# A change to a kernel

A Trainium2 kernel in raw Bass. Each change is traced through the code before it is run; then its result is given, and at the end why.

## The inputs

From the reference program:

~~~python
kernel_name = 'mk_cond_seq_d4_seqx_r8_38a781'
~~~

The reference program's inputs, by name, type and shape:

~~~text
x: float32 [32, 128, 144]
cond_1152: float32 [32, 144]
L0_cond_w_adaln: float32 [144, 864]
L0_cond_b_adaln: float32 [864]
L0_cond_w_qkv: float32 [144, 432]
L0_cond_b_qkv: float32 [432]
L0_cond_w_proj: float32 [144, 144]
L0_cond_b_proj: float32 [144]
L0_cond_w_gate: float32 [144, 4]
L0_cond_w1: float32 [4, 144, 576]
L0_cond_b1: float32 [4, 576]
L0_cond_w2: float32 [4, 576, 144]
L0_cond_b2: float32 [4, 144]
L1_cond_W_qkv: float32 [144, 432]
L1_cond_b_qkv: float32 [432]
L1_cond_W_proj: float32 [144, 144]
L1_cond_b_proj: float32 [144]
L1_cond_W_fc1: float32 [144, 576]
L1_cond_b_fc1: float32 [576]
L1_cond_W_fc2: float32 [576, 144]
L1_cond_b_fc2: float32 [144]
L1_cond_W_ada: float32 [144, 864]
L1_cond_b_ada: float32 [864]
L2_cond_g1: float32 [1]
L2_cond_g2: float32 [1]
L2_cond_qkv_w: float32 [432, 144]
L2_cond_qkv_b: float32 [432]
L2_cond_qg: float32 [1]
L2_cond_kg: float32 [1]
L2_cond_proj_w: float32 [144, 144]
L2_cond_proj_b: float32 [144]
L2_cond_fc1_w: float32 [576, 144]
L2_cond_fc1_b: float32 [576]
L2_cond_fc2_w: float32 [144, 576]
L2_cond_fc2_b: float32 [144]
L2_cond_ada_w: float32 [864, 144]
L2_cond_ada_b: float32 [864]
L3_cond_qkv_w: float32 [144, 432]
L3_cond_qkv_b: float32 [432]
L3_cond_proj_w: float32 [144, 144]
L3_cond_proj_b: float32 [144]
L3_cond_fc1_w: float32 [144, 576]
L3_cond_fc1_b: float32 [576]
L3_cond_fc2_w: float32 [576, 144]
L3_cond_fc2_b: float32 [144]
L3_cond_ada_w: float32 [144, 864]
L3_cond_ada_b: float32 [864]
~~~

## The kernel

This version passes the check below. Parts that the changes do not touch are left out, as marked.

~~~python
import math
from contextlib import ExitStack
from functools import partial
import concourse.bass as bass
from concourse import mybir
F32 = mybir.dt.float32
F32R = mybir.dt.float32r
BF16 = mybir.dt.bfloat16
I32 = mybir.dt.int32
ALU = mybir.AluOpType
ACT = mybir.ActivationFunctionType
AX = mybir.AxisListType
# ... lines 13 to 17 left out
G = 4
# ... lines 19 to 35 left out
CR = 64
# ... lines 37 to 44 left out
UNITS = 8
# ... lines 46 to 57 left out
ORDER = norm_order()
NTH = {k: i for i, k in enumerate(ORDER)}
# ... lines 60 to 82 left out
def build(nc, io):
    ctx = ExitStack()
    with ctx:
# ... lines 86 to 202 left out
        q_vw, q_vr, q_mask = sem("q_vw"), sem("q_vr"), sem("q_mask")
# ... lines 204 to 209 left out
        a_si, a_gt, a_ht, a_p1, a_qt = sem("a_si"), sem("a_gt"), sem("a_ht"), sem("a_p1"), sem("a_qt")
# ... lines 211 to 213 left out
        d_mv, d_hm, d_hr, d_rep = sem("d_mv"), sem("d_hm"), sem("d_hr"), sem("d_rep")
        d_r1, d_sm, d_mt, d_rec = sem("d_r1"), sem("d_sm"), sem("d_mt"), sem("d_rec")
# ... lines 216 to 219 left out
        g_x, g_ew, g_ox, d_xn = sem("g_x"), sem("g_ew"), sem("g_ox"), sem("d_xn")
# ... lines 221 to 253 left out
        def _(sp):
# ... lines 255 to 332 left out
            def write_parts(l, n):
                p = n % 2
                if n >= 2:
                    for s in range(2):
                        sp.wait_ge(q_r[(n - 2) % 3][s], fetched(n - 2))
                for m in range(3):
                    sp.wait_ge(a_p1, CR + 3 * n + m + 1)
                    sp.wait_ge(g_p2, CR + 3 * n + m + 1)
                    sp.wait_ge(g_p3, CR + 3 * n + m + 1)
                    for side in range(2):
                        a = max(0, QK_DIMS * m - D * side)
                        b = min(D, QK_DIMS * (m + 1) - D * side)
                        if a >= b:
                            continue
                        r0 = H * (a + D * side) - QK_ROWS * m
                        src = parts[r0:r0 + H * (b - a), m]
                        if l < 3:
                            sp.dma_start(qk_scr[p, side, :, a:b].rearrange("a d h t -> (d h) a t"), src).then_inc(q_w, 16)
                            continue
                        for part in range(3):
                            sp.dma_start(tok_scr[p, side, :, :, part, a:b].rearrange("c b d h w -> (d h) (c b) w"),
                                         src[:, part].rearrange("r (a w) -> r a w", w=32)).then_inc(q_w, 16)
            def read_parts(l, n):
                p, r = n % 2, n % 3
                if 1 <= n < 3:
                    sp.wait_ge(d_mod, CR + L)
                    sp.wait_ge(s_mod, CR + L)
                if n >= 3:
                    sp.wait_ge(s_st, CR + 8 * (n - 2))
                    sp.wait_ge(s_sm, CR + 8 * (n - 2))
                if n == 26:
                    sp.wait_ge(s_v, CR + 2 * 26)
                if n in (8, 10):
                    sp.wait_ge(d_hg, CR + NT * (1 if n == 8 else 8))
                sp.wait_ge(q_w, written(n))
                for s in range(2):
                    for side, runs in enumerate(RUNS):
                        row = 64 * s
                        for first, many in runs:
                            if l < 3:
                                src = qk_scr[p, side, first:first + many, :, 8 * s:8 * s + 8].rearrange("a d h t -> (a d) (h t)")
                                dst = qk[row:row + many * D, side, r].rearrange("r h t -> r (h t)")
                            else:
                                src = tok_scr[p, side, 2 * s:2 * s + 2, :, first:first + many] \
                                    .rearrange("c b a d h w -> (a d) (c b) (h w)")
                                dst = qk[row:row + many * D, side, r]
                            sp.dma_start(dst, src).then_inc(q_r[r][s], 16)
                            row += many * D
# ... lines 381 to 385 left out
            def masks_in():
                sp.wait_ge(s_st, CR + 8 * 24)
                sp.wait_ge(s_sm, CR + 8 * 24)
                for r in range(3):
                    for s in range(2):
                        for side in range(2):
                            row = 64 * s + KS
                            sp.dma_start(qk[row:row + TB, side, r].rearrange("r h t -> r (h t)")
                                         .rearrange("r (x t) -> r x t", t=T),
                                         maskb[:, side, :].unsqueeze(1).to_broadcast([TB, 8 * G, T])) \
                                .then_inc(q_mask, 16)
            def attention(l):
                n0, m0 = 8 * l, 16 * l
                if l == 0:
                    write_parts(0, 0)
                    read_parts(0, 0)
                    for i in range(L):
                        save_gates(i)
                    write_parts(0, 1)
                    read_parts(0, 1)
                    sp.wait_ge(q_gs[0], 16)
                    load_gates(0)
                    sp.dma_start(X[:, 4 * G:B, :], xv[:, 4 * G:B, :]).then_inc(q_x4, 16)
                    for i in range(NEAR, NST + NEAR):
# ... lines 410 to 418 stand in the diff
                        read_parts(l, n0 + g + 2)
                        if l == 3:
                            turn_values(n0 + g + 2)
                    load_gates(m0 + g + 1)
                    if l == 0:
                        far_weights(g)
                    if l == 0 and g == 7:
                        spread_weights(0)
                    if l == 0 and 1 <= g <= 4:
                        for i in range(3 + 2 * g, 5 + 2 * g):
                            load_chunk(i)
# ... lines 430 to 435 left out
            def mlp(l):
                m0, n = 16 * l + 8, 8 * l + 8
# ... lines 438 to 441 left out
                    sp.dma_start(b2rows.rearrange("t e c -> t (e c)"),
                                 io.moe_b2.rearrange("e c -> (e c)").unsqueeze(0).to_broadcast([128, E * C])) \
                        .then_inc(q_b2, 16)
                for g in range(8):
                    if g < 7 or l < 3:
                        load_gates(m0 + g + 1)
                    if l == 0 and g in (1, 2, 3):
                        sp.dma_start(wqkv[:, g, :], io.qkv_w[g][0:CM, :]).then_inc(q_wq[g - 1], 16)
                        sp.dma_start(wproj[:, g, :], io.proj_w[g][0:CM, :]).then_inc(q_wq[g - 1], 16)
                    if l == 0 and g < 7:
                        spread_weights(g + 1)
# ... lines 453 to 461 stand in the diff
                        sp.wait_ge(g_x, CR + 2 * (m0 + g + 1))
                        sp.dma_start(io.out.rearrange("b t c -> t b c")[:, G * g:G * g + G, :], X[:, G * g:G * g + G, :]) \
                            .then_inc(q_out, 16)
            for l in range(L):
                attention(l)
                mlp(l)
            sp.wait_ge(q_out, 16 * NG)
        @block.tensor
        def _(pe):
            for x in (s_ada, s_ht, s_hr, s_qk, s_qt, s_v, s_sm, s_mt, s_st, s_pv, s_otok, s_ont, s_onr, s_pj, s_fc1,
# ... lines 472 to 493 left out
            def t_main(k, o):
                i = NTH[k]
# ... lines 496 to 499 left out
            def t_rem(k, o):
                i = NTH[k]
# ... lines 502 to 506 left out
            def wait_normed(k):
                pe.wait_ge(a_ht, CR + 4 * (NTH[k] + 1))
                pe.wait_ge(d_hr, CR + NTH[k] + 1)
            def q_and_k(l, n, m, o):
                out = bank[o][0:QK_ROWS, :]
                if l == 2:
                    pe.wait_ge(g_qn, CR + 2 * (n - 16) + (2 if m else 1))
                    qs, _ = by_token(n)
                    for b in range(G):
                        mm = pe.transpose(out[:, T * b:T * b + T], qs[:, b, QK_ROWS * m:QK_ROWS * m + QK_ROWS], ident[:])
                    mm.then_inc(s_qk, 1)
                    return
                k = 16 * l + n % 8
                cols = slice(QK_ROWS * m, QK_ROWS * m + QK_ROWS)
                wait_normed(k)
                h, r = hT[:, slot_of(k), :], hr[:, slot_of(k), :]
                if l == 3:
                    h, r = (x.rearrange("c (b i y z) -> c y b i z", b=G, i=TB, y=4) for x in (h, r))
                pe.matmul(out, wqkv[:, l, cols], h, start=True, stop=False)
                pe.matmul(out, rqkv[:, l, cols], r, start=False, stop=True).then_inc(s_qk, 1)
            def q_and_k_by_token(n, b, o):
                k = 32 + n % 8
                wait_normed(k)
                at = slice(T * b, T * b + T)
                pe.matmul(bank[o][:, 0:2 * C], hT[:, slot_of(k), at], wqkv[:, 2, 0:2 * C], start=True, stop=False)
                pe.matmul(bank[o][:, 0:2 * C], hr[:, slot_of(k), at], rqkv[:, 2, 0:2 * C], start=False, stop=True) \
                    .then_inc(s_qt, 1)
# ... lines 534 to 556 left out
            def scores_for_max(l, U):
                n = U // UNITS
                pe.wait_ge(d_sm, CR + U)
                if U % UNITS == 0:
                    for s in range(2):
                        pe.wait_ge(q_r[n % 3][s], fetched(n))
                for i in range(4):
                    for s in range(2):
                        mm = pe.matmul(bank[s][:, T * i:T * i + T], operand(l, 0, n, U, s, i),
                                       operand(l, 1, n, U, s, i), start=True, stop=True)
                mm.then_inc(s_sm, 1)
            def turn_max(P):
                pe.wait_ge(d_sm, CR + 2 * (P + 1))
                pe.wait_ge(d_mt, CR + P)
                pe.transpose(bank[7][:].bitcast(BF16)[:, 0:T], negm[:, P % G].rearrange("t s j -> t (s j)"), identb[:]) \
                    .then_inc(s_mt, 1)
            def scores(l, U):
                n, u = U // UNITS, U % UNITS
                pe.wait_ge(a_exp, CR + U)
                pe.wait_ge(d_mt, CR + U // 2 + 1)
                for i in range(4):
                    at = slice(T * i, T * i + T)
                    for s in range(2):
                        pe.matmul(bank[2 + s][:, at], operand(l, 1, n, U, s, i), operand(l, 0, n, U, s, i),
                                  start=True, stop=False)
                    for s in range(2):
                        half = slice(64 * s, 64 * s + 64)
                        mm = pe.matmul(bank[2 + s][:, at], one_hot(half, 64 * s + 4 * (u % 2) + i, [64, T]), mT[half, u // 2, :],
                                       start=False, stop=True)
                mm.then_inc(s_st, 1)
# ... lines 587 to 647 left out
            def start_layer(l):
                U0 = 64 * l
                for i in range(AHEAD):
                    scores_for_max(l, U0 + i)
                    if i in (2, 4):
                        turn_max((U0 + i) // 2 - 1)
                scores(l, U0)
            def attention(l):
                n0, m0, last = 8 * l, 16 * l, 64 * l + 64
                if l == 0:
# ... lines 658 to 664 left out
                    for m in range(3):
                        q_and_k(l, 0, m, m)
# ... lines 667 to 672 left out
                    for m in range(3):
                        pe.wait_ge(d_r1, CR + m + 1)
                        q_and_k(l, 1, m, m)
# ... lines 676 to 678 left out
                    pe.wait_ge(d_hm, CR + 8)
                    t_rem(2, 5)
                    pe.wait_ge(a_ht, CR + 8)
# ... lines 682 to 688 left out
                    pe.wait_ge(d_r1, CR + 6)
# ... lines 690 to 697 left out
                for g in range(8):
                    n, m = n0 + g, m0 + g
                    new = turned_at(l, g)
                    for u in range(UNITS):
                        U = UNITS * n + u
# ... lines 703 to 706 left out
                        if U + AHEAD < last:
                            scores_for_max(l, U + AHEAD)
                        if U + 1 < last:
                            scores(l, U + 1)
                        if u % 2 == 0 and (g or u):
                            nb = U // 2 - 1
                            pe.wait_ge(d_mt, CR + min(nb + 3, last // 2))
                            pe.wait_ge(d_on, CR + nb)
                            to_tokens(nb)
                        if l == 0 and (g, u) == (6, 6):
                            pe.wait_ge(a_ht, CR + 4 * (NTH[m0 + 9] + 1))
# ... lines 718 to 722 left out
                        if u == 1:
                            pe.wait_ge(a_v, CR + 2 * n + 2)
                            if g == 0 and l > 0:
                                pe.wait_ge(d_gate, CR + 2 * m0)
# ... lines 727 to 729 left out
                        if u == 0 and new is not None:
                            if g == 0:
                                if l:
                                    pe.wait_ge(d_gate, CR + 2 * m0)
# ... lines 734 to 738 left out
                        if u == 1 and g > 0:
                            if new is not None:
                                pe.wait_ge(d_hm, CR + 4 * (NTH[new] + 1))
# ... lines 742 to 755 left out
                        if u < 3 and g < 6:
                            if u:
                                pe.wait_ge(d_r1, CR + 3 * (n + 2) + u)
# ... lines 759 to 762 left out
                            q_and_k(l, n + 2, u, 6)
                        if u == 3 and new is not None:
                            if g < 6:
                                pe.wait_ge(d_r1, CR + 3 * (n + 2) + 3)
# ... lines 767 to 773 left out
                        elif u == 6 and g < 6:
                            pe.wait_ge(a_ht, CR + 4 * (NTH[new] + 1))
# ... lines 776 to 778 left out
                            else:
                                pe.wait_ge(d_hm, CR + 4 * (NTH[new] + 1))
                            values(l, n + 2, 1, 5)
            def values_unit(g, u, n, m, new):
                if u == 5 and g < 7:
                    pe.wait_ge(a_ht, CR + 4 * (NTH[new] + 1))
# ... lines 785 to 787 left out
                    else:
                        pe.wait_ge(d_hm, CR + 4 * (NTH[new] + 1))
# ... lines 790 to 796 left out
            def by_token_unit(g, u, n, m, new):
                if u == 0 and new is not None:
                    if g < 6:
                        pe.wait_ge(a_qt, CR + 4 * (n + 2 - 16) + 4)
                    else:
                        pe.wait_ge(d_r1, CR + 3 * (n + 1) + 3)
                    t_main(new, 6)
                if u == 1 and g < 6:
                    pe.wait_ge(a_ht, CR + 4 * (NTH[new] + 1))
                    values(2, n + 2, 0, 6)
                if 2 <= u < 5 and g < 6:
                    if u == 2:
                        pe.wait_ge(a_v, CR + 2 * (n + 2) + 1)
                    else:
                        pe.wait_ge(d_r1, CR + 3 * (n + 2) + u - 2)
                    q_and_k(2, n + 2, u - 2, 6)
                if u == 5 and g < 5:
                    if g:
                        pe.wait_ge(d_gate, CR + 2 * m)
                    else:
                        pe.wait_ge(d_hm, CR + 4 * (NTH[new] + 1))
                    q_and_k_by_token(n + 3, 0, 5)
                    pe.wait_ge(d_r1, CR + 3 * (n + 2) + 3)
                    q_and_k_by_token(n + 3, 1, 6)
                if u == 6 and g < 5:
                    for b, o in ((2, 5), (3, 6)):
                        pe.wait_ge(a_qt, CR + 4 * (n + 3 - 16) + b - 1)
                        q_and_k_by_token(n + 3, b, o)
# ... lines 825 to 830 left out
            def mlp(l):
                m0, N = 16 * l + 8, 8 * l + 8
                M = 16 * l + 16
# ... lines 834 to 855 left out
                def expert_second(g, j):
                    i, (e, t) = NT * g + j, TILES[j]
                    for q in range(2 if j == 0 else 0):
                        if g:
                            pe.wait_ge(d_y, CR + 2 * (g - 1) + q + 1)
                        elif q == 0:
                            pe.wait_ge(a_ot, CR + 4 * N)
                            pe.wait_ge(d_gate, CR + 2 * m0 - 2)
# ... lines 864 to 874 left out
                def second(g, f0, b):
                    k, q, i1 = l - 1, b // 2, m0 + g
                    if b % 2 == 0:
                        if g == 0:
                            pe.wait_ge(a_ot, CR + 4 * N)
                            pe.wait_ge(d_gate, CR + 2 * m0 - 2)
# ... lines 881 to 890 left out
                U0 = UNITS * N
                def first_turn():
                    pe.wait_ge(d_hm, CR + 4 * (NTH[M + 2] + 1))
                    turn_max(U0 // 2)
                def turn(k, i6, i7):
                    pe.wait_ge(*i6)
                    t_main(k, 6)
                    pe.wait_ge(*i7)
                    t_rem(k, 7)
                def before(g):
                    m = m0 + g + 1
                    if g == 1:
# ... lines 903 to 910 stand in the diff
                        if l == 1:
                            return (a_v, CR + 2 * n + 2), (a_v, CR + 2 * n + 1)
                        if l == 2 and g == 5:
                            return (a_vt, CR + 1), (a_vt, CR + 2)
                        if l == 2:
                            n = N
                        return (a_v, CR + 2 * n + 1), (a_v, CR + 2 * n + 2)
                    return (a_ht, CR + 4 * (NTH[m - 1] + 1) if m - 1 >= m0 else 0), (d_hm, CR + 4 * (NTH[m - 1] + 1))
                def after_tile(g, t):
                    if g == 0 and t == 1:
                        pe.wait_ge(d_mt, CR + 4 * N)
                        pe.wait_ge(d_on, CR + 4 * N - 1)
                        to_tokens(4 * N - 1)
                    if g == 0 and t == 2:
                        pe.wait_ge(a_ht, CR + 4 * (NTH[m0 + 1] + 1))
# ... lines 926 to 930 left out
                    if l < 3 and g in (5, 7) and t == 1:
# ... lines 932 to 934 left out
                            values(l + 1, n, 0, 7)
                            pe.wait_ge(a_qt, CR + 4 * (n - 16) + 4)
                            values(l + 1, n, 1, 6)
                        else:
                            make = values_by_dim if l == 2 else partial(values, l + 1)
                            pe.wait_ge(d_r1, CR + 3 * n + 2)
                            make(n, 0, 6)
                            pe.wait_ge(d_r1, CR + 3 * n + 3)
                            make(n, 1, 7)
                    if l == 2 and g == 7 and t == 3:
                        pe.wait_ge(a_vt, CR + 3)
# ... lines 946 to 961 stand in the diff
                    first_of = turned_mlp(l, g)[0] if turned_mlp(l, g) else None
                    if l < 3 and g in (3, 5) and b == 1:
                        i = NTH[first_of]
                        turn(M + (g - 3) // 2, (a_ht, CR + 4 * (i + 1)), (d_hm, CR + 4 * (i + 1)))
                    if l == 1 and g in (4, 6):
                        n = N + (g - 4) // 2
                        o = 7 - b % 2
                        if b == 0:
                            pe.wait_ge(d_hm, CR + 4 * (NTH[first_of] + 1))
                        elif b == 1:
                            pe.wait_ge(a_ht, CR + 4 * (NTH[first_of] + 1))
                        else:
                            pe.wait_ge(a_qt, CR + 4 * (n - 16) + b - 1)
# ... lines 975 to 995 stand in the diff
                            pe.wait_ge(d_hm, CR + 4 * (NTH[first_of] + 1))
                        elif b == 2:
                            pe.wait_ge(a_ht, CR + 4 * (NTH[first_of] + 1))
                        else:
                            pe.wait_ge(d_r1, CR + 3 * n + 1)
                        q_and_k(l + 1, n, b - 1, 7 if b != 2 else 6)
                def expert_step(g, h):
                    for j in range(NT):
                        expert_first(g, j, h)
                        if j < KT:
# ... lines 1006 to 1019 left out
                        if g == 7 and j >= NT - AHEAD:
                            if j == NT - AHEAD:
                                pe.wait_ge(d_ct, CR + 8)
                            scores_for_max(l + 1, UNITS * N + j - NT + AHEAD)
                    for j in range(NT - BEHIND, NT):
                        expert_second(g, j)
                        if g == 7 and j == NT - 3:
                            first_turn()
                        if g == 7 and j == NT - 2:
                            pe.wait_ge(a_gelu, CR + fc1_base[1])
                            scores(1, U0)
                for g in range(8):
                    h = slot_of(m0 + g)
                    wait_normed(m0 + g)
                    if l == 0:
                        expert_step(g, h)
                        continue
                    f0 = fc1_base[l] + KT * g
                    for t in range(KT):
                        first(f0, h, t)
                        after_tile(g, t)
                    for b in range(G):
                        second(g, f0, b)
                        after_seq(g, b)
                    if g == 0:
# ... lines 1045 to 1061 stand in the diff
                attention(l)
                mlp(l)
        @block.scalar
        def _(act):
            for x in (a_si, a_gt, a_ht, a_p1, a_qt, a_sq, a_exp, a_v, a_ot, a_ont, a_gelu, a_ha, a_oa,
                      a_vt):
                act.sem_inc(x, CR)
            def mod_main(k, o, seqs=range(G)):
                l, w, g = k // 16, k % 16 // 8, k % 8
                act.wait_ge(s_ht, CR + NTH[k] + 1)
                if k == 0:
                    act.wait_ge(d_mod, CR + 1)
                for b in seqs:
                    at = G * g + b
                    act.activation(hT[:, slot_of(k), T * b:T * b + T], bank[o][:, T * b:T * b + T], ACT.Identity,
                                   scale=modm[:, l, 2 * w + 1, at:at + 1], bias=modm[:, l, 2 * w, at:at + 1]) \
                        .then_inc(a_ht, 1)
            outs, rounds = [], []
            def round_rem(k):
                act.wait_ge(d_hm, CR + 4 * (NTH[k] + 1))
                act.wait_ge(d_hr, CR + NTH[k])
# ... lines 1083 to 1085 left out
            def part1(n, m, o):
                act.wait_ge(s_qk, CR + 3 * n + m + 1)
                if n:
                    act.wait_ge(q_w, written(n - 1))
                act.activation(parts[:, m, 0, :], bank[o][0:QK_ROWS, :], ACT.Copy).then_inc(a_p1, 1)
            def head_squares(n, b, o):
                i = 4 * (n - 16) + b
                qs, sq = by_token(n)
                act.wait_ge(s_qt, CR + i + 1)
                act.wait_ge(d_ss, CR + i - 1)
                act.activation(sq[:, b % 2, :], bank[o][:, 0:2 * C], ACT.Square).then_inc(a_sq, 1)
                if b == 0:
                    act.wait_ge(s_qk, CR + 3 * n)
                act.activation(qs[:, b, :], bank[o][:, 0:2 * C], ACT.Copy).then_inc(a_qt, 1)
# ... lines 1100 to 1141 left out
            def attention(l):
                n0, m0, last = 8 * l, 16 * l, 64 * l + 64
                if l == 0:
# ... lines 1145 to 1147 left out
                    for m in range(3):
                        part1(0, m, m)
# ... lines 1150 to 1154 left out
                    for m in range(3):
                        part1(1, m, m)
# ... lines 1157 to 1167 left out
                for g in range(8):
                    n, m = n0 + g, m0 + g
                    new = turned_at(l, g)
                    q0 = 2 if l == 2 else 0
                    for u in range(UNITS):
                        U = UNITS * n + u
                        if q0 < u <= q0 + 3 and g < 6:
                            part1(n + 2, u - q0 - 1, 6)
# ... lines 1176 to 1198 left out
                        if l == 2 and g < 5 and u in (5, 6):
                            head_squares(n + 3, 2 * u - 10, 5)
                            head_squares(n + 3, 2 * u - 9, 6)
            def mlp(l):
                m0, N = 16 * l + 8, 8 * l + 8
                M = 16 * l + 16
# ... lines 1205 to 1207 left out
                def after_tile(g, t):
                    if g == 0 and t == 3:
                        out_main(N - 1, 6)
                    if l < 3 and g in (5, 7) and t == 2:
                        n = N + (g - 5) // 2
                        if l == 2:
                            values_by_dim_out(n, 0, 6)
                            values_by_dim_out(n, 1, 7)
                        else:
                            values_out(l + 1, n, 0, 7 if l == 1 else 6)
                            values_out(l + 1, n, 1, 6 if l == 1 else 7)
# ... lines 1219 to 1239 stand in the diff
                def expert_step(g):
                    turned, nxt = turned_mlp(l, g), (g - 4) // 2
                    for j in range(NT):
                        i = NT * g + j
                        act.wait_ge(s_fc1, CR + i + 1)
                        if i >= KT and j == KT - 1:
                            act.wait_ge(s_y, CR + 2 * g)
                        elif i == KT - 1:
                            act.wait_ge(q_cww, 16)
                        elif i >= KT:
                            act.wait_ge(s_k, CR + (i - KT) - (i - KT) // NT + 1)
# ... lines 1251 to 1261 left out
                        if g in (4, 6) and j in (8, 10, 12):
                            m = (j - 8) // 2
                            part1(N + nxt, m, 6 if m == 1 else 7)
                for g in range(8):
                    if l == 0:
                        expert_step(g)
                        if g == 7:
                            exp_table()
                        continue
                    f0 = fc1_base[l] + KT * g
                    for t in range(KT):
                        i, rows = f0 + t, min(128, HID - 128 * t)
                        act.wait_ge(s_fc1, CR + i + 1)
                        if t == 0:
                            act.wait_ge(s_y, CR + y_base[l] + 2 * g)
                        act.activation(hid[0:rows, t, :], bank[2 + i % 2][0:rows, :], func).then_inc(a_gelu, 1)
# ... lines 1278 to 1288 stand in the diff
                act.wait_ge(d_ms, CR + l + 1)
                act.activation(gsb[:, l, :], bank[7][0:2 * B, 2 * C:3 * C], ACT.Tanh if l == 2 else ACT.Copy) \
                    .then_inc(a_gt, 1)
            act.dma_start(si[:], io.cT[0:CM]).then_inc(q_si, 16)
            act.dma_start(ident[:], io.ident).then_inc(q_id, 16)
            act.wait_ge(d_set, CR + 1)
            act.dma_start(sir[0:CR_CH], io.cT[CM:C]).then_inc(q_si, 16)
            act.dma_start(masks[:], io.masks).then_inc(q_id, 16)
            act.wait_ge(q_si, 16 * 2)
            act.activation(si[:], si[:], ACT.Silu).then_inc(a_si, 1)
            act.activation(sir[0:CR_CH], sir[0:CR_CH], ACT.Silu).then_inc(a_si, 1)
# ... lines 1300 to 1310 left out
        def _(dve):
            for x in (d_set, d_wa, d_ws, d_mod, d_stat, d_mv, d_hm, d_hr, d_r1, d_sm, d_mt, d_rec, d_on, d_onr, d_gate,
# ... lines 1313 to 1333 left out
            def stats(k, seqs=range(G)):
                i, g = NTH[k], k % 8
                if k >= 8:
                    dve.wait_ge(g_x, CR + 2 * (k - 7))
# ... lines 1338 to 1345 left out
            def normalise(k):
                i, l, g = NTH[k], k // 16, k % 8
                p = i % 2
                dve.wait_ge(g_rs, CR + i + 1)
                dve.wait_ge(d_mv, CR + 4 * (i + 1))
                dve.wait_ge(s_hr, CR + i - 1)
                dve.wait_ge(s_ht, CR + i - 1)
                for b in range(G):
                    x = X[:, G * g + b, :]
                    if l == 2:
                        dve.tensor_scalar(xn[:, p, b, :], x, rstd[:, p, b:b + 1], None, ALU.mult).then_inc(d_xn, 1)
                    else:
                        dve.tensor_scalar(xn[:, p, b, :], x, mv[:, p, b, 0:1], rstd[:, p, b:b + 1],
                                          ALU.subtract, ALU.mult).then_inc(d_xn, 1)
            def mod_rem(k, o):
                l, w, g = k // 16, k % 16 // 8, k % 8
                dve.wait_ge(s_hr, CR + NTH[k] + 1)
                dve.wait_ge(d_hr, CR + NTH[k])
                for b in range(G):
                    at = G * g + b
                    dve.tensor_scalar(hmod[:, T * b:T * b + T], bank[o][0:REM - 2, T * b:T * b + T],
                                      modr[:, l, 2 * w + 1, at:at + 1], modr[:, l, 2 * w, at:at + 1], ALU.mult, ALU.add) \
                        .then_inc(d_hm, 1)
            def split_rem(k):
                dve.wait_ge(a_ha, CR + NTH[k] + 1)
                dve.scalar_tensor_tensor(hr[0:REM - 2, slot_of(k), :], hhi[:].bitcast(F32), masks[0:REM - 2, 0:1], hmod[:],
                                         ALU.mult, ALU.add).then_inc(d_hr, 1)
            def rest1(n, m, o):
                i = 3 * n + m
                dve.wait_ge(a_p1, CR + i + 1)
                dve.wait_ge(g_p3, CR + i - 1)
                dve.tensor_tensor(res[:, i % 2, :], bank[o][0:QK_ROWS, :], parts[:, m, 0, :], ALU.subtract) \
                    .then_inc(d_r1, 1)
            def head_sums(n, seqs=range(G)):
                r = n - 16
                _, sq = by_token(n)
                dve.wait_ge(d_nw, CR + 12 * r)
                for b in seqs:
                    dve.wait_ge(a_sq, CR + 4 * r + b + 1)
                    dve.tensor_reduce(ss[:, b, :].rearrange("t (w h) -> t w h", w=2),
                                      sq[:, b % 2, :].rearrange("t (w d h) -> t w h d", w=2, d=D), AX.X, ALU.add) \
                        .then_inc(d_ss, 1)
# ... lines 1388 to 1407 left out
            def head_max(l, U):
                u = U % UNITS
                dve.wait_ge(s_sm, CR + U + 1)
                if u % 2 == 0:
                    dve.wait_ge(s_mt, CR + U // 2 - 3)
                dve.tensor_reduce(negm[:, u // 2, :, 4 * (u % 2):4 * (u % 2) + 4],
                                  pairs[0][:].rearrange("q s (h k) -> q s h k", k=T),
                                  AX.X, ALU.max, negate=True).then_inc(d_sm, 1)
            def max_out(P):
                dve.wait_ge(s_mt, CR + P + 1)
                dve.wait_ge(s_st, CR + 2 * (P - G + 1))
                dve.tensor_copy(mT[:, P % G, :], bank[7][:].bitcast(BF16)[:, 0:T]).then_inc(d_mt, 1)
# ... lines 1420 to 1435 left out
            def gated(i1, q, src):
                dve.wait_ge(q_g[i1 % 2], 16 * (i1 // 2 + 1))
                dve.wait_ge(g_x, CR + 2 * i1 + q - 1)
# ... lines 1439 to 1442 left out
            def attention(l):
                n0, m0, last = 8 * l, 16 * l, 64 * l + 64
                if l == 0:
# ... lines 1446 to 1450 left out
                    normalise(0)
# ... lines 1452 to 1456 left out
                    normalise(1)
                    for m in range(3):
                        rest1(0, m, m)
# ... lines 1460 to 1464 left out
                    normalise(2)
                    for m in range(3):
                        rest1(1, m, m)
# ... lines 1468 to 1478 left out
                if l == 1:
                    dve.wait_ge(d_gate, CR + 2 * m0)
                for U in range(AHEAD if l == 0 else 0):
                    head_max(l, U)
# ... lines 1483 to 1486 left out
                if l == 2:
                    head_factors(n0 + 2, True, (1,))
                for g in range(8):
                    n, m = n0 + g, m0 + g
# ... lines 1491 to 1493 left out
                    for u in range(UNITS):
                        U = UNITS * n + u
                        if u % 2 == 1 and U + 3 < last:
                            max_out((U + 3) // 2)
                        if q0 < u <= q0 + 3 and g < 6:
                            rest1(n + 2, u - q0 - 1, 6)
                        if U + AHEAD < last:
                            head_max(l, U + AHEAD)
# ... lines 1502 to 1518 left out
                        if l == 2 and g < 5 and u >= 6:
                            head_sums(n + 3, range(2 * u - 12, 2 * u - 10))
# ... lines 1521 to 1581 left out
            def mlp(l):
                m0, N = 16 * l + 8, 8 * l + 8
# ... lines 1584 to 1598 left out
                def biases(g, e):
# ... lines 1600 to 1603 left out
                    if e == 0:
                        dve.wait_ge(d_cw, CR + 16 * (g + 1))
                        if g:
                            dve.wait_ge(d_gate, CR + 2 * (m0 + g))
# ... lines 1608 to 1622 left out
                def expert_step(g):
                    turned, ready, nxt = turned_mlp(l, g), prepared_mlp(l, g), (g - 4) // 2
                    b0 = 0 if g else 5
                    for j in range(NT):
# ... lines 1627 to 1641 left out
                        if g in (4, 6) and j in (9, 11, 13):
                            m = (j - 9) // 2
                            rest1(N + nxt, m, 6 if m == 1 else 7)
# ... lines 1645 to 1651 left out
                        if j - at in range(len(ready)):
                            normalise(ready[j - at])
                        if g == 0 and j in (9, 10):
                            dve.wait_ge(s_pj, CR + 2 * N - 1 + j - 9)
                            gated(m0 - 1, j - 9, pair_of(6 + j - 9))
                        if g == 7 and j >= NT - AHEAD:
                            head_max(l + 1, UNITS * N + j - NT + AHEAD)
                    if g == 7:
                        max_out(UNITS * N // 2)
                    for q in range(2):
                        add_biases(g, q)
                    for q in range(2):
                        dve.wait_ge(d_y, CR + 2 * g + q + 1)
                        gated(m0 + g, q, acc[:, 2 * q:2 * q + 2, :])
                U0 = UNITS * N
                for g in range(8):
                    i1 = m0 + g
                    if l == 0:
                        expert_step(g)
                        continue
# ... lines 1672 to 1690 stand in the diff
                    for k in prepared_mlp(l, g) if g < 7 else []:
                        stats(k)
                    if l == 2 and g in (4, 6):
                        for j in range(3):
                            rest1(N + (g - 4) // 2, j, 6 if j == 1 else 7)
# ... lines 1696 to 1703 stand in the diff
                        for q in range(2):
                            dve.wait_ge(s_pj, CR + 2 * N - 1 + q)
                            gated(m0 - 1, q, pair_of(6 + q))
                    if l == 2 and g == 7:
                        head_max(3, U0 + 3)
                        head_max(3, U0 + 4)
                    for q in range(2):
                        dve.wait_ge(s_y, CR + y_base[l] + 2 * g + q + 1)
# ... lines 1712 to 1722 stand in the diff
                    dve.wait_ge(s_mod, CR + l)
                src = bank[7][0:2 * B, 0:2 * C].rearrange("b (s c) -> b s c", s=2)
                dve.tensor_copy(mods_m, src[:, :, 0:CM])
                dve.tensor_copy(mods_r, src[:, :, CM:C].unsqueeze(2).to_broadcast([2 * B, 2, 4, CR_CH])).then_inc(d_ms, 1)
            def take_mods(l):
                dve.wait_ge(s_mod, CR + l + 1)
                for out, src in ((modm[:, l], bank[4][:, 0:4 * B]), (modr[:, l], bank[4][0:REM - 2, 4 * B:8 * B])):
                    out = out.rearrange("c (w s) b -> c w s b", s=2)
                    src = src.rearrange("c (s w b) -> c w s b", s=2, b=B)
                    dve.tensor_copy(out[:, :, 0, :], src[:, :, 0, :])
                    ins = dve.tensor_scalar(out[:, :, 1, :], src[:, :, 1, :], 1.0, None, ALU.add)
# ... lines 1734 to 1755 left out
        def _(pool):
            for x in (g_zero, g_set, g_ra, g_rb, g_rc, g_rd, g_rs, g_xn, g_xr, g_p2, g_p3, g_x, g_ew, g_ox, g_qn, g_rg):
# ... lines 1758 to 1762 left out
            def factor(k):
                i, l, g = NTH[k], k // 16, k % 8
# ... lines 1765 to 1785 left out
            def rows(k):
                i, l, g = NTH[k], k // 16, k % 8
# ... lines 1788 to 1798 left out
            def copies(k):
                i = NTH[k]
# ... lines 1801 to 1804 left out
            def parts23(n, m):
                i = 3 * n + m
                pool.wait_ge(d_r1, CR + i + 1)
                pool.tensor_copy(parts[:, m, 1, :], res[:, i % 2, :]).then_inc(g_p2, 1)
                pool.wait_ge(g_p2, CR + i + 1)
                pool.tensor_tensor(parts[:, m, 2, :], res[:, i % 2, :], parts[:, m, 1, :], ALU.subtract).then_inc(g_p3, 1)
                pool.wait_ge(g_p3, CR + i + 1)
# ... lines 1812 to 1828 left out
            def add_to_x(i1):
                g = i1 % 8
                for q in range(2):
                    pool.wait_ge(d_gate, CR + 2 * i1 + q + 1)
                    x = X[:, G * g + 2 * q:G * g + 2 * q + 2, :]
                    pool.tensor_tensor(x, x, gx[:, q, :, :], ALU.add).then_inc(g_x, 1)
# ... lines 1835 to 1840 left out
            def attention(l):
                n0, m0 = 8 * l, 16 * l
                if l == 0:
# ... lines 1844 to 1847 left out
                    for m in range(3):
                        parts23(0, m)
# ... lines 1850 to 1852 left out
                    for m in range(3):
                        parts23(1, m)
                    prepare(3)
                for g in range(8):
                    n = n0 + g
# ... lines 1858 to 1864 left out
                    else:
                        pool.wait_ge(g_x, CR + 2 * m0)
                    if l == 2 and g < 6:
                        scale_heads(n + 2)
                    if g < 6:
                        for m in range(3):
                            parts23(n + 2, m)
                    if g > 0:
                        add_to_x(m0 + g - 1)
                    prepare(turned_at(l, g + 1) if g < 6 else 16 * l + 8 + g - 4)
            def mlp(l):
                m0, N = 16 * l + 8, 8 * l + 8
# ... lines 1877 to 1886 stand in the diff
                        scale_heads(N + (g - 4) // 2)
                    if g == 0:
                        add_to_x(m0 - 1)
                    for m in range(3):
                        if l == 0 and g < 7 and m == 1:
                            powers(g + 1)
# ... lines 1893 to 1907 stand in the diff
            ones = V[:].rearrange("t p b v -> t (p b) v")[:, :, 0:H * VS].rearrange("t a (h e) -> t a h e", e=VS)
            pool.memset(ones[:, :, :, D], 1.0).then_inc(g_set, 1)
            pool.wait_ge(g_set, CR + 1)
            pool.wait_ge(d_set, CR + 1)
            for l in range(L):
                attention(l)
                mlp(l)
class Inputs:
    pass
def kernel(**inputs):
    import numpy as np
# ... lines 1919 to 1985 left out
~~~

## The check

Each version is built for the chip and then run in the instruction-level simulator with its race detector on. The run must end, and the outputs must be finite and agree with the reference within bounds. A version can fail by a data race, a semaphore race, a deadlock, NaN or inf, wrong values, a read of memory that it has not written, or a refusal by the build. The simulator fills memory that was never written with NaN and refuses most reads of bytes that still belong to an earlier tile.

## Change 1, to the kernel above

~~~diff
--- before.py
+++ after.py
@@ -410,9 +410,6 @@
                         load_chunk(i)
                     for i in range(1, L):
                         sp.wait_ge(q_gs[i], 16)
-                if l == 2:
-                    write_parts(l, n0 + 1)
-                    read_parts(l, n0 + 1)
                 for g in range(8):
                     if g < 6:
                         write_parts(l, n0 + g + 2)
@@ -453,9 +450,9 @@
                     if l < 3 and l != 1 and g in (4, 6):
                         write_parts(l + 1, n + (g - 4) // 2)
                         read_parts(l + 1, n + (g - 4) // 2)
-                    if l == 1 and g == 6:
-                        write_parts(l + 1, n)
-                        read_parts(l + 1, n)
+                    if l == 1 and g in (5, 7):
+                        write_parts(l + 1, n + (g - 5) // 2)
+                        read_parts(l + 1, n + (g - 5) // 2)
                     if l == 2 and g in (5, 7):
                         turn_values(n + (g - 5) // 2)
                     if l == 3:
@@ -903,8 +900,6 @@
                         return (d_gate, CR + 2 * m0 - 1), (d_gate, CR + 2 * m0)
                     if l < 3 and g in (4, 6):
                         k = M + (g - 4) // 2
-                        if l == 1 and g == 6:
-                            return (d_r1, CR + 3 * N + 3), (d_r1, CR + 3 * N + 2)
                         return (a_ht, CR + 4 * (NTH[k] + 1)), (d_hm, CR + 4 * (NTH[k] + 1))
                     if l < 3 and g in (5, 7):
                         n = N + (g - 5) // 2
@@ -946,16 +941,11 @@
                         values(3, N, 0, 6)
                         pe.wait_ge(a_vt, CR + 4)
                         values(3, N, 1, 7)
-                    if l == 1 and g == 6 and t == 1:
-                        pe.wait_ge(d_hm, CR + 4 * (NTH[M + 1] + 1))
-                        q_and_k(2, N, 1, 7)
-                    if l == 1 and g == 6 and t == 3:
-                        pe.wait_ge(d_r1, CR + 3 * N + 1)
-                        q_and_k(2, N, 2, 6)
-                    if l in (1, 2) and g == 7 and t == 4:
-                        if l == 2:
-                            pe.wait_ge(q_mask, 16 * 12)
-                        scores_for_max(l + 1, U0)
+                    if l == 1 and g == 7 and t >= 3:
+                        q_and_k(2, N + 1, t - 3, t - 3)
+                    if l == 2 and g == 7 and t == 4:
+                        pe.wait_ge(q_mask, 16 * 12)
+                        scores_for_max(3, U0)
                     if t == 4 and g > 0 and turned_mlp(l, g):
                         turn(turned_mlp(l, g)[0], *before(g))
                 def after_seq(g, b):
@@ -975,21 +965,31 @@
                         q_and_k_by_token(n, b, o)
                     if l < 3 and g == 4 and b == 0:
                         pe.wait_ge(q_wq[l], 32)
-                    if l in (1, 2) and g == 7:
+                    if l == 2 and g == 7:
+                        if b == 1:
+                            first_turn()
+                        if b == 2:
+                            scores(3, U0)
+                        scores_for_max(3, U0 + 1 + b)
+                    if l == 1 and g == 5 and b in (0, 1, 3):
+                        m = (0, 1, 1, 2)[b]
+                        if m == 2:
+                            pe.wait_ge(d_r1, CR + 3 * N + 1)
+                        q_and_k(2, N, m, m % 2)
+                    if l == 1 and g == 7:
                         if b == 0:
-                            scores_for_max(l + 1, U0 + 1)
-                        if b == l % 2 + 1:
+                            pe.wait_ge(d_r1, CR + 3 * (N + 1) + 1)
+                            q_and_k(2, N + 1, 2, 0)
+                        if b == 1:
+                            pe.wait_ge(d_r1, CR + 3 * (N + 1) + 3)
+                            scores_for_max(2, U0)
+                        if b == 2:
+                            scores_for_max(2, U0 + 1)
+                        if b == 3:
+                            q_and_k_by_token(N + 2, 0, 6)
                             first_turn()
-                            scores_for_max(l + 1, U0 + 2)
-                        if b == l % 2 + 2:
-                            scores(l + 1, U0)
-                        if l == 2 and b >= 2:
-                            scores_for_max(l + 1, U0 + 1 + b)
-                    if l == 1 and g in (5, 7) and b == 3:
-                        pe.wait_ge(a_ht, CR + 4 * (NTH[M + (g - 3) // 2] + 1))
-                        q_and_k(2, N + (g - 5) // 2, 0, 6)
-                    if l == 1 and g == 7 and b == 3:
-                        scores_for_max(2, U0 + 3)
+                            scores_for_max(2, U0 + 2)
+                            scores(2, U0)
                     if l in (0, 2) and g in (4, 6) and b > 0:
                         n = N + (g - 4) // 2
                         if b == 1:
@@ -1045,17 +1045,14 @@
                         project(l, N - 1, 0, 6)
                         project(l, N - 1, 1, 7)
                 if l == 1:
-                    pe.wait_ge(d_mt, CR + U0 // 2 + 1)
-                    q_and_k(2, N + 1, 1, 7)
-                    pe.wait_ge(d_r1, CR + 3 * (N + 1) + 1)
-                    q_and_k(2, N + 1, 2, 6)
-                    scores_for_max(2, U0 + 4)
-                    for b in range(G):
-                        if b < 2:
-                            pe.wait_ge(d_r1, CR + 3 * (N + 1) + 2 + b)
+                    for b in range(1, G):
+                        if b == 1:
+                            pe.wait_ge(d_mt, CR + U0 // 2 + 1)
                         else:
                             pe.wait_ge(a_qt, CR + 4 * (N + 2 - 16) + b - 1)
-                        q_and_k_by_token(N + 2, b, 7 - b % 2)
+                        q_and_k_by_token(N + 2, b, 6 + b % 2)
+                        if b < 3:
+                            scores_for_max(2, U0 + 2 + b)
             pe.wait_ge(a_si, CR + 2)
             pe.wait_ge(q_id, 16 * 2)
             for l in range(L):
@@ -1219,21 +1216,24 @@
                     if l == 2 and g == 7 and t == 4:
                         values_out(3, N, 0, 6)
                         values_out(3, N, 1, 7)
-                    if l == 1 and g == 6 and t in (2, 4):
-                        part1(N, t // 2, 7 if t == 2 else 6)
+                    if l == 1 and g == 7 and t >= 3:
+                        part1(N + 1, t - 3, t - 3)
                 def after_tiles(g):
                     if g == 0:
                         out_rem(N - 1, 7)
                     for k in turned_mlp(l, g):
                         mod_main(k, 6)
                         round_rem(k)
+                        if l == 1 and g == 5:
+                            for m in range(3) if k > M else range(0):
+                                part1(N, m, m % 2)
                     if l < 3 and g == 7:
                         exp_table()
+                    if l == 1 and g == 7:
+                        part1(N + 1, 2, 0)
                     if l == 1 and g in (4, 6):
                         for b in range(G):
                             head_squares(N + (g - 4) // 2, b, 7 - b % 2)
-                    if l == 1 and g in (5, 7):
-                        part1(N + (g - 5) // 2, 0, 6)
                     if l in (0, 2) and g in (4, 6):
                         for m in range(3):
                             part1(N + (g - 4) // 2, m, 6 if m == 1 else 7)
@@ -1278,11 +1278,9 @@
                         after_tile(g, t)
                     after_tiles(g)
                 if l == 1:
-                    part1(N + 1, 1, 7)
-                    part1(N + 1, 2, 6)
                     act.wait_ge(s_y, CR + y_base[2])
                     for b in range(G):
-                        head_squares(N + 2, b, 7 - b % 2)
+                        head_squares(N + 2, b, 6 + b % 2)
                         if b == 1:
                             weights(2, UNITS * N)
             def gates(l):
@@ -1672,19 +1670,27 @@
                     if g == 0:
                         normed(4 * N - 1)
                         split_out(N - 1, 7)
-                    if l < 3 and g in (6,) and l == 1:
-                        rest1(N, 1, 7)
-                        rest1(N, 2, 6)
                     if l in (1, 2) and g == 7:
                         stats(16 * l + 19)
                         if l == 2:
                             normalise(16 * l + 19)
-                        head_max(l + 1, U0)
+                            head_max(3, U0)
+                        else:
+                            rest1(N + 1, 0, 0)
+                            rest1(N + 1, 1, 1)
                     for k in turned_mlp(l, g):
                         mod_rem(k, 7)
-                        if l in (1, 2) and g == 7:
-                            head_max(l + 1, U0 + 1)
+                        if l == 1 and g == 7:
+                            rest1(N + 1, 2, 0)
+                            head_max(2, U0)
+                        if l == 2 and g == 7:
+                            head_max(3, U0 + 1)
                         split_rem(k)
+                        if l == 1 and g == 5:
+                            for m in range(2) if k > 16 * l + 16 else range(0):
+                                rest1(N, m, m % 2)
+                    if l == 1 and g == 7:
+                        head_max(2, U0 + 1)
                     if l in (1, 2) and g == 7:
                         max_out(U0 // 2)
                         head_max(l + 1, U0 + 2)
@@ -1696,8 +1702,8 @@
                     if l == 1 and g in (4, 6):
                         head_sums(N + (g - 4) // 2)
                         head_factors(N + (g - 4) // 2)
-                    if l == 1 and g in (5, 7):
-                        rest1(N + (g - 5) // 2, 0, 6)
+                    if l == 1 and g == 5:
+                        rest1(N, 2, 0)
                     for k in prepared_mlp(l, g) if g < 7 else []:
                         normalise(k)
                     if g == 0:
@@ -1712,11 +1718,10 @@
                         gated(i1, q, pair_of(4 + q))
                 if l == 1:
                     head_max(2, U0 + 3)
-                    rest1(N + 1, 1, 7)
-                    rest1(N + 1, 2, 6)
+                    head_sums(N + 2, range(0, 2))
+                    normalise(16 * l + 19)
                     head_max(2, U0 + 4)
-                    normalise(16 * l + 19)
-                    head_sums(N + 2)
+                    head_sums(N + 2, range(2, 4))
             def mods_out(l):
                 dve.wait_ge(s_ada, CR + l + 1)
                 if l:
@@ -1877,10 +1882,6 @@
                 for g in range(8):
                     if g == 0:
                         copy_rest(N - 1)
-                    if l == 1 and g == 6:
-                        pool.wait_ge(g_x, CR + 2 * (m0 + 6))
-                        parts23(N, 1)
-                        parts23(N, 2)
                     for k in prepared_mlp(l, g):
                         factor(k)
                     if l == 1 and g in (4, 6):
@@ -1893,15 +1894,13 @@
                         if l in (0, 2) and g in (4, 6):
                             parts23(N + (g - 4) // 2, m)
                     if l == 1 and g in (5, 7):
-                        parts23(N + (g - 5) // 2, 0)
+                        pool.wait_ge(g_x, CR + 2 * (m0 + g))
+                        for m in range(3):
+                            parts23(N + (g - 5) // 2, m)
                     for k in prepared_mlp(l, g):
                         copies(k)
                         pool.wait_ge(g_xr, CR + NTH[k] + 1)
                     add_to_x(m0 + g)
-                if l == 1:
-                    pool.wait_ge(g_x, CR + 2 * (m0 + 8))
-                    parts23(N + 1, 1)
-                    parts23(N + 1, 2)
             pool.memset(V[:], 0.0).then_inc(g_zero, 1)
             pool.memset(ebase[:], math.e)
             pool.wait_ge(g_zero, CR + 1)
~~~

### Trace

1. Hunks in order.
- SP attention: `write_parts`/`read_parts` of n=17 leave layer 2's start.
- SP mlp: for l=1, n=16 goes out at g=5 and n=17 at g=7.
- PE `before`: the g=6 special pair of `d_r1` waits goes.
- PE `after_tile`: the g=6 transposes in banks 7/6 go. At g=7, t>=3, `q_and_k(2, N+1, t-3, t-3)` uses banks 0/1. The layer 3 score stays.
- PE `after_seq`: n=16 transposes at g=5 in banks 0,1,0; at g=7 m=2 in bank 0, then scores and token 0 of n=18 in bank 6.
- PE tail: tokens 1..3 in banks 7,6,7.
- ACT: `part1` and `head_squares` follow those banks.
- DVE: `rest1`, `head_max`, `head_sums` and `normalise(35)` are reordered.
- Pool: `parts23` of all three m at g=5 and g=7.

2. For l=1, N=16, m0=24, M=32. Is the new g=5 code run once? PE turns M+1=33 at g=5, b=1, beside `turned_mlp(l, g)[0]`, which is m0+6=30 by the pattern of `before`. `range(3) if k > M` then runs for 33 only. The helper itself is left out; the PE lines printed agree with this reading.

3. g=5, banks 0/1. `q_and_k(2,16,0,0)` waits `g_qn` CR+1, m=1 waits CR+2; Pool's `scale_heads(16)` at g=4 supplies both. The last earlier reader of banks 0/1 is `head_max` of U=127. PE has passed `d_mt >= CR + 4*N`, and that `max_out` follows the `head_max` calls on DVE through `turn_max`'s `d_sm` wait. m=2 reuses bank 0 after `d_r1 >= CR+49`, raised by `rest1(16,0,0)`, which itself waited for `a_p1` CR+49. Both readers of bank 0 are therefore finished.

4. Can g=5 block itself? ACT runs part1 m=0, m=1, then m=2, which waits `s_qk` CR+51. That transpose needs `rest1(16,0)`, which DVE issues after `split_rem(33)`; `split_rem` needs `round_rem(33)`, issued on ACT before the parts. `rest1(16,2,0)` waits `g_p3 >= CR+49`, i.e. Pool's `parts23(16,0)`, which waits only `g_x` CR+58 (additions through 28) and `d_r1` CR+49. Pool's third part then waits CR+51. DVE issues `stats` before `rest1(16,2)`, so Pool's `factor` is served first. No cycle.

5. `res` has two slots, i%2. i=50 overwrites i=48's slot after `g_p3` CR+49; i=53 overwrites i=51's after CR+52. The wait `CR + i - 1` covers each.

6. g=6: `before(6)` now returns waits on 33, the last tenant of banks 6/7. Nothing else enters 6/7 between g=5, b=1 and g=6, t=4, since the n=16 transposes moved to 0/1. `head_squares(17, 0)` waits `s_qk` CR+51, met by g=5's third transpose, so the `qs` data is no longer needed.

7. g=7, t=3: bank 0 is rewritten behind `g_qn` CR+3. Does that cover `rest1(16,2,0)`? `g_qn` CR+3 comes from Pool's `scale_heads(17)` at g=6, after `parts23(16,2)` waited `d_r1` CR+51. The chain is ordered by semaphores. Bank 1's reader, `rest1(16,1,1)`, is earlier still.

8. What if KT were 6, making t-3=2? KT is left out. The heads (two s of 8) give H=16, and 3C must fit in the 512 columns of `bank[7]`. With D=9, C=144 and 2C=3·96; a hidden width of 4C gives 5 tiles. The separate m=2 at b=0 agrees, so t=3,4.

9. g=7 chain. b=0: `d_r1` CR+52 from `rest1(17,0,0)`, then m=2 into bank 0. b=1: `d_r1` CR+54, so both banks are read; `scores_for_max(2,128)` needs fetched(16), sent by SP at g=5. b=2: `d_sm` CR+129 from `head_max(2,128)`, issued after `rest1(17,2,0)`. `rest1(17,2)` needs `part1(17,2,0)`, issued after `round_rem(34)`, whose `d_hm` comes from the `mod_rem(34)` already issued. b=3: `wait_normed(34)` frees bank 6; `first_turn` waits `d_hm` of 34, freeing bank 7, and `d_sm` CR+130. `head_max(2,129)` has its scores from b=2. `scores(2,U0)` waits `d_mt` CR+65, from `max_out(64)` next on DVE. Banks 2/3 hold first-layer tiles that the gelu reads; `second`'s waits on them are left out, but the old code also issued `scores` at b=3.

10. Tail. Token 1 in bank 7 waits `d_mt` CR+65, so the maxima are copied. Token 2 in bank 6 waits `a_qt` CR+9, token 3 in bank 7 waits CR+10: each is the reader of the same bank two tokens before. ACT's `6 + b % 2` matches. DVE: `head_max(131)`, sums 0 and 1, `normalise(35)`, `head_max(132)`, sums 2 and 3. ACT's square b=2 waits `d_ss` CR+9, served by the first sums. PE's score 132 waits `d_sm` CR+132, already past. Pool may wait in `copies(35)` for `normalise(35)`, but `gated(31,1)` needs only `g_x` CR+62. No ring forms.

11. Bank 7 now ends with token 3 instead of token 2. Layer 2's next `turn_max` (P=65) writes bank 7, and its printed waits, `d_sm` and `d_mt`, do not name ACT's read of token 3. Its call and any `a_qt` wait stand in lines 690-697 or 703-706, left out. A wait tuned to token 2 (CR+11) would leave a race; one for CR+12 would not. The old code needed some such wait too, as token 2 sat in bank 7. The page cannot settle it.

12. DMA side. `part1(17,…)` waits written(16), from SP's g=5 writes. `read_parts(17)` waits `s_st` CR+120, which layer 1 reached; slot 2 held n=14, so it is free. `q_r` is one semaphore per slot and half. `part1(18,…)` later waits written(17), issued at g=7.

13. Layer 2's split branches keep the old order: 129-style score at b=0, turn at b=1, scores at b=2, the last at b=3.

14. Weighing: every printed reuse closes. The riskiest new access is bank 0 at g=7, t=3, closed by `g_qn` CR+3 through Pool's `d_r1` wait. The remaining doubt is bank 7 at layer 2's start, which would be a data race. The forecast is a pass.

Verdict before the run: it passes the check (chance of passing: 69 in 100).

### Result

The version passed the check. It also gave the right result on a Trainium2 chip.

## Why change 1 passed

A near version deadlocked:

~~~text
DeadlockException: Deadlock detected!
simulate(): machine quiescent with 18 timeline(s) still parked — deadlock:
  Core 0: DVE waits for PL, PL waits for DVE.
  Core 0: DVE is stuck at I-24121 (TensorTensor, kernel.py:1375): g_p3 (Sem216) is 112 and must be >= 113. PL I-27409 (TensorTensor, kernel.py:1813) would add 1, but comes 5 instructions after I-27401, where PL is stuck; 47 more instructions would add
~~~

From that version to this one:

~~~diff
--- before.py
+++ after.py
@@ -1688,5 +1688,5 @@
                         split_rem(k)
                         if l == 1 and g == 5:
-                            for m in range(3) if k > 16 * l + 16 else range(0):
+                            for m in range(2) if k > 16 * l + 16 else range(0):
                                 rest1(N, m, m % 2)
                     if l == 1 and g == 7:
@@ -1703,4 +1703,6 @@
                         head_sums(N + (g - 4) // 2)
                         head_factors(N + (g - 4) // 2)
+                    if l == 1 and g == 5:
+                        rest1(N, 2, 0)
                     for k in prepared_mlp(l, g) if g < 7 else []:
                         normalise(k)
~~~

The place where this could most easily have broken is the third remainder of n=16 at g=5.

`rest1(N, 2, 0)` has i = 50, so `dve.wait_ge(g_p3, CR + i - 1)` asks for 64 + 49 = 113. Only the first of Pool's parts for n=16, `parts23(16, 0)`, raises `g_p3` to 113. Pool issues `factor(k)` for `prepared_mlp(l, g)` before those parts. On DVE, `stats(k)` for the same list comes after the `turned_mlp` loop.

The near version ran `range(3)` inside that loop, so DVE waited for `g_p3` before issuing `stats`. Its message shows this wait: `g_p3` is 112 and must be 113, the Pool instruction that adds 1 stands behind I-27401, and DVE and PL wait for each other. I-27401 is likely inside `factor`, whose waits are left out.

This version keeps `range(2)`, whose `g_p3` waits reach only 112, and places `rest1(N, 2, 0)` after `stats` and before `normalise`. Pool can then pass `factor`, run `parts23(16, 0)` and release DVE.

The rule comes from the code and the message: a wait may not precede, on its own queue, work that the other queue needs before it can post. The pass in the simulator and the right result on the chip are separate findings.

The trace in hindsight. The forecast was right. Step 4 decided it: "DVE issues `stats` before `rest1(16,2)`, so Pool's `factor` is served first", which is what the near version lacked. Two phrases in step 10 are false, both harmless. "already past": score 132 waits `d_sm` CR+132, posted by `head_max(131)`; token 2 before it waits only `a_qt` CR+9 and the counts of `wait_normed(34)`. "needs only `g_x` CR+62": `gated(31,1)` also waits `q_g[1]` at 256. The "waits only" of step 4 likewise omits the wait of `parts23(16,0)` on `g_p2` CR+49, harmless because Pool raises that count itself. Steps 2 and 8 guess at helpers and sizes; steps 4, 9, 10 and 11 touch left-out lines. The pass settles, for the simulator, the bank 7 doubt of step 11: no race was reported. Which line orders it is not printed.

To carry over. When a wait on another engine's count moves within a queue, list what that engine must pass before it posts the count, and check that none of it is fed by work issued later on the waiting queue.
